# A change to a kernel

A Trainium2 kernel in Tile for eight cores. Each change is traced through the code before it is run; then its result is given, and at the end why.

## The inputs

From the reference program:

~~~python
kernel_name = 'mk_prb_d1_jaxref_r4_67fb46'
~~~

The reference program's inputs, by name, type and shape, before any split over the cores:

~~~text
L0_attn_x: bfloat16 [16, 512, 256]
L0_attn_Wq: bfloat16 [256, 256]
L0_attn_bq: bfloat16 [256]
L0_attn_Wk: bfloat16 [256, 256]
L0_attn_bk: bfloat16 [256]
L0_attn_Wv: bfloat16 [256, 256]
L0_attn_bv: bfloat16 [256]
L0_attn_Wo: bfloat16 [256, 256]
L0_attn_bo: bfloat16 [256]
L0_ffn_gate_weight: bfloat16 [16, 256]
L0_ffn_expert_up: bfloat16 [16, 256, 128]
L0_ffn_expert_down: bfloat16 [16, 128, 256]
L0_ffn_shared_up: bfloat16 [256, 512]
L0_ffn_shared_down: bfloat16 [512, 256]
~~~

## The kernel

This version passes the check below.

~~~python
import contextlib
import numpy as np
import concourse.bass as bass
from concourse import mybir
from concourse.libnrt import (
    PhysicalAddress,
    get_dma_mask_from_physical,
    logical_to_physical_core_id,
)
BF = mybir.dt.bfloat16
F32 = mybir.dt.float32
I32 = mybir.dt.int32
U16 = mybir.dt.uint16
ALU = mybir.AluOpType
ACT = mybir.ActivationFunctionType
AX = mybir.AxisListType
ENG = mybir.EngineType
N_CORES = 8
P = 128
H = 256
NT = 8
NB = 2
TPB = 4
E = 16
I = 128
PIECES = [(0, 2), (2, 4), (4, 6), (6, 7), (7, 8)]
def input_shard_spec():
    return {"L0_attn_x": (("core_a", "core_b", "hbm"), None, None)}
def _const_bf():
    r = np.zeros((P, 32), dtype=np.float32)
    for c in range(P):
        r[c, (127 - c) // 4] = 16.0 ** ((127 - c) % 4)
    return np.concatenate([np.eye(P, dtype=np.float32), r], axis=1)
def _const_f():
    tagb = (4 * (np.arange(P) // 32) * 0x1111).astype(np.float32)[:, None]
    idx = np.arange(4, dtype=np.float32)
    row = np.concatenate([3.0 - idx, idx]).astype(np.float32)
    bits = np.concatenate([3 - np.arange(4), 7 - np.arange(8)]).astype(np.int32).view(np.float32)
    row = np.concatenate([row, bits])
    return np.concatenate([tagb, np.tile(row[None, :], (P, 1))], axis=1).astype(np.float32)
def kernel(tc, ins, outs):
    nc = tc.nc
    out = outs[0]
    x = ins["L0_attn_x"]
    wq, wk, wv, wo = (ins["L0_attn_W" + c] for c in "qkvo")
    bq, bk, bv, bo = (ins["L0_attn_b" + c] for c in "qkvo")
    gate = ins["L0_ffn_gate_weight"]
    eup, edn = ins["L0_ffn_expert_up"], ins["L0_ffn_expert_down"]
    sup, sdn = ins["L0_ffn_shared_up"], ins["L0_ffn_shared_down"]
    cb_arr = _const_bf()
    cf_arr = _const_f()
    cb_d = nc.inline_tensor(cb_arr.astype(mybir.dt.np(BF)))
    cf_d = nc.inline_tensor(cf_arr)
    with contextlib.ExitStack() as es:
        wp = es.enter_context(tc.tile_pool(name="w", bufs=1))
        ap = es.enter_context(tc.tile_pool(name="a", bufs=1))
        rp = es.enter_context(tc.tile_pool(name="r", bufs=2))
        mp = es.enter_context(tc.tile_pool(name="mm", bufs=4, space=bass.MemoryType.PSUM))
        hp = es.enter_context(tc.tile_pool(name="ht", bufs=2, space=bass.MemoryType.PSUM))
        cp = es.enter_context(tc.tile_pool(name="acc", bufs=2, space=bass.MemoryType.PSUM))
        gath = ap.tile([P, N_CORES, NT, H], BF, name="gath")
        mine = ap.tile([P, NT, H], BF, name="mine")
        cc = es.enter_context(
            tc.collective(
                replica_groups=[list(range(N_CORES))], shared_outs=[gath[:]], sems=len(PIECES)
            )
        )
        es.enter_context(
            tc.manual_schedule(engines={ENG.PE, ENG.Activation, ENG.DVE, ENG.Pool, ENG.SP})
        )
        def mm(shape=(P, 512), dt=F32):
            return mp.tile(list(shape), dt, name="mm", tag="mm")
        def ht(shape=(P, 512), dt=F32):
            return hp.tile(list(shape), dt, name="ht", tag="ht")
        def acc(shape=(P, 512), dt=F32):
            return cp.tile(list(shape), dt, name="acc", tag="acc")
        xin = ap.tile([P, NT, H], BF, name="xin")
        cb = wp.tile([P, P + 32], BF, name="cb")
        cf = wp.tile([P, 21], F32, name="cf")
        wqn = wp.tile([P, 2, H], BF, name="wqn")
        wkn = wp.tile([P, 2, H], BF, name="wkn")
        won = wp.tile([P, 2, H], BF, name="won")
        wvn = wp.tile([P, 2, H], BF, name="wvn")
        gn = wp.tile([E + 1, H], BF, name="gn")
        brow = wp.tile([2, 2, H], BF, name="brow")
        bob = wp.tile([P, H], BF, name="bob")
        sun = wp.tile([P, 2, 512], BF, name="sun")
        sdw = wp.tile([P, 4, H], BF, name="sdw")
        wu = [wp.tile([P, 4, 512], BF, name=f"wu{k}") for k in range(2)]
        wd = wp.tile([P, 4, 4, H], BF, name="wd")
        def load_x(pr):
            b, n = divmod(2 * pr, TPB)
            nc.sync.dma_start(
                out=xin[:, 2 * pr : 2 * pr + 2, :],
                in_=x[b].rearrange("(p n) c -> p n c", n=TPB)[:, n : n + 2, :],
            )
        def load_w(e, dst, src):
            e.dma_start(out=dst[:], in_=src.rearrange("(k p) c -> p k c", p=P))
        nc.gpsimd.memset(brow[:], 1.0)
        load_x(0)
        nc.scalar.dma_start(out=cb[:], in_=cb_d[:, :])
        load_w(nc.scalar, wkn, wk)
        load_x(1)
        nc.sync.dma_start(out=gn[0:E, :], in_=gate[:, :])
        nc.sync.dma_start(out=gn[E : E + 1, :], in_=bv[None, :])
        load_w(nc.scalar, wqn, wq)
        load_x(2)
        load_x(3)
        nc.sync.dma_start(out=brow[0:1, 0, :], in_=bk[None, :])
        nc.sync.dma_start(out=brow[0:1, 1, :], in_=bq[None, :])
        nc.scalar.dma_start(out=cf[:], in_=cf_d[:, :])
        load_w(nc.sync, won, wo)
        load_w(nc.sync, wvn, wv)
        nc.sync.dma_start(out=bob[:], in_=bo[None, :].to_broadcast([P, H]))
        load_w(nc.sync, sun, sup)
        for k in range(2):
            nc.sync.dma_start(
                out=wu[k][:].rearrange("p b (m i) -> p (b m) i", m=4),
                in_=eup[:, k * P : (k + 1) * P, :].rearrange("e p i -> p e i"),
            )
        load_w(nc.sync, sdw, sdn)
        nc.sync.dma_start(
            out=wd[:].rearrange("p b m c -> p (b m) c"),
            in_=edn.rearrange("e p c -> p e c"),
        )
        ident = cb[:, 0:P]
        rmat = cb[:, P : P + 32]
        tagb = cf[:, 0:1]
        lohi = cf[:, 1:9]
        gidx = cf[:, 5:9]
        gbits = cf[:, 9:13].bitcast(I32)
        sbits = cf[:, 13:21].bitcast(I32)
        ones = wp.tile([P, P], BF, name="ones")
        nc.vector.memset(ones[:], 1.0)
        warm = wp.tile([P, 512], BF, name="warm")
        nc.vector.memset(warm[:], 1.0)
        neg1 = wp.tile([P, 1], F32, name="neg1")
        nc.vector.memset(neg1[:], -1.0)
        mhalf = wp.tile([P, 2], F32, name="mhalf")
        nc.gpsimd.memset(mhalf[:], -0.5)
        dmy = wp.tile([P, 1], F32, name="dmy")
        nc.scalar.activation(dmy[:], neg1[:], ACT.Exp)
        def warmup(n):
            wps = ht()
            for _ in range(n):
                nc.tensor.matmul(wps[:], ones[:], warm[:], start=True, stop=True)
        warmup(6)
        def transpose_w(src, name):
            ps = acc((P, 2, H), BF)
            for k in range(2):
                for o in range(2):
                    nc.tensor.transpose(
                        ps[:, k, o * P : (o + 1) * P], src[:, o, k * P : (k + 1) * P], ident
                    )
            dst = wp.tile([P, 2, H], BF, name=name)
            nc.scalar.copy(dst[:], ps[:])
            return dst
        st = ap.tile([P, NT, 6], F32, name="st")
        mv = ap.tile([P, NT, 2], F32, name="mv")
        vpe = ap.tile([P, NT], F32, name="vpe")
        rstd = ap.tile([P, NT], F32, name="rstd")
        nmr = ap.tile([P, NT], F32, name="nmr")
        xn = ap.tile([P, NT, H], BF, name="xn")
        xb = ap.tile([P, NT, H], F32, name="xb")
        xT = [ap.tile([P, 2, TPB * P], BF, name=f"xT{b}") for b in range(NB)]
        ke = ap.tile([P, NT, H], BF, name="ke")
        kf = ap.tile([P, NT, H], BF, name="kf")
        kps = {}
        def xTt(t, k):
            b, n = divmod(t, TPB)
            return xT[b][:, k, n * P : (n + 1) * P]
        def stats(p):
            for t in (2 * p, 2 * p + 1):
                nc.vector.bn_stats(st[:, t, :], xin[:, t, :])
            for t in (2 * p, 2 * p + 1):
                nc.vector.bn_aggr(mv[:, t, :], st[:, t, :])
            sl = slice(2 * p, 2 * p + 2)
            nc.vector.tensor_scalar(vpe[:, sl], mv[:, sl, 1], 1e-5, None, ALU.add)
            nc.gpsimd.tensor_tensor(rstd[:, sl], vpe[:, sl], mhalf[:], ALU.pow)
        def apply(p):
            t0, t1 = 2 * p, 2 * p + 1
            nc.vector.scalar_tensor_tensor(
                nmr[:, t1 : t1 + 1], mv[:, t1, 0:1], -1.0, rstd[:, t1 : t1 + 1], ALU.mult, ALU.mult
            )
            nc.vector.tensor_scalar(
                xn[:, t0, :], xin[:, t0, :], mv[:, t0, 0:1], rstd[:, t0 : t0 + 1],
                ALU.subtract, ALU.mult,
            )
            nc.scalar.activation(
                xn[:, t1, :], xin[:, t1, :], ACT.Identity,
                bias=nmr[:, t1 : t1 + 1], scale=rstd[:, t1 : t1 + 1],
            )
        lps = acc((P, NT, E))
        def transpose_x(p):
            tp = ht((P, 2, 2, P), BF)
            b, n0 = divmod(2 * p, TPB)
            for n in range(2):
                for k in range(2):
                    nc.tensor.transpose(
                        tp[:, k, n, :], xn[:, 2 * p + n, k * P : (k + 1) * P], ident
                    )
            nc.scalar.copy(
                xT[b][:, :, n0 * P : (n0 + 2) * P], tp[:].rearrange("p k n c -> p k (n c)")
            )
        def logits(p):
            for t in (2 * p, 2 * p + 1):
                for k in range(2):
                    nc.tensor.matmul(
                        lps[:, t, :], xTt(t, k), gT[:, k, 0:E], start=(k == 0), stop=(k == 1)
                    )
        def k_mm(p):
            ps = mm((P, 2, H))
            for n in range(2):
                for k in range(2):
                    nc.tensor.matmul(
                        ps[:, n, :], xTt(2 * p + n, k), wkT[:, k, :], start=(k == 0), stop=False
                    )
                nc.tensor.matmul(ps[:, n, :], ones[0:2, :], brow[:, 0, :], start=False, stop=True)
            kps[p] = ps
        def k_exp(p):
            nc.scalar.activation(ke[:, 2 * p : 2 * p + 2, :], kps[p][:], ACT.Exp, bias=neg1[:])
        def k_fin(p):
            sl = slice(2 * p, 2 * p + 2)
            nc.vector.scalar_tensor_tensor(
                kf[:, sl, :].rearrange("p n c -> p (n c)"),
                ke[:, sl, :].rearrange("p n c -> p (n c)"), 1.0,
                kps[p][:].rearrange("p n c -> p (n c)"), ALU.min, ALU.max,
            )
        stats(0)
        stats(1)
        gps = ht((P, 2, 32), BF)
        for k in range(2):
            nc.tensor.transpose(
                gps[:, k, 0 : E + 1], gn[:, k * P : (k + 1) * P], ident[0 : E + 1, 0 : E + 1]
            )
        gT = wp.tile([P, 2, E + 1], BF, name="gT")
        wkT = transpose_w(wkn, "wkT")
        nc.scalar.copy(gT[:], gps[:, :, 0 : E + 1])
        apply(0)
        transpose_x(0)
        logits(0)
        stats(2)
        apply(1)
        k_mm(0)
        transpose_x(1)
        logits(1)
        wqT = transpose_w(wqn, "wqT")
        stats(3)
        apply(2)
        k_mm(1)
        transpose_x(2)
        logits(2)
        apply(3)
        k_mm(2)
        k_exp(0)
        transpose_x(3)
        logits(3)
        k_exp(1)
        k_fin(0)
        k_fin(1)
        k_mm(3)
        T = NT
        ex = ap.tile([P, T * E], F32, name="ex")
        nc.scalar.activation(ex[:], lps[:].rearrange("p t e -> p (t e)"), ACT.Exp, scale=-1.0)
        e1 = ap.tile([P, T * E], F32, name="e1")
        nc.vector.tensor_scalar(e1[:], ex[:], 1e30, 1.0, ALU.min, ALU.add)
        sc = ap.tile([P, T * E], F32, name="sc")
        nc.vector.reciprocal(sc[:], e1[:])
        s5 = sc[:].rearrange("p (x a b) -> p x a b", a=2, b=2)
        mx = ap.tile([P, T * 4, 2], F32, name="mx")
        u = ap.tile([P, T * 4, 2], F32, name="u")
        nc.vector.tensor_tensor(mx[:], s5[:, :, :, 0], s5[:, :, :, 1], ALU.max)
        nc.vector.tensor_tensor(u[:], s5[:, :, :, 0], s5[:, :, :, 1], ALU.add)
        t1 = ap.tile([P, T * 4], F32, name="t1")
        nc.vector.tensor_tensor(t1[:], mx[:, :, 0], mx[:, :, 1], ALU.add)
        u1 = ap.tile([P, T * 4], F32, name="u1")
        nc.vector.tensor_tensor(u1[:], u[:, :, 0], u[:, :, 1], ALU.max)
        gs = ap.tile([P, T, 4], F32, name="gs")
        nc.vector.tensor_tensor(gs[:].rearrange("p t g -> p (t g)"), t1[:], u1[:], ALU.max)
        gk = ap.tile([P, T, 4], F32, name="gk")
        nc.vector.scalar_tensor_tensor(
            gk[:].bitcast(I32), gs[:].bitcast(I32), -4,
            gbits.unsqueeze(1).to_broadcast([P, T, 4]), ALU.bitwise_and, ALU.bitwise_or,
        )
        gt = ap.tile([P, T, 4, 4], F32, name="gt")
        nc.vector.tensor_tensor(
            gt[:], gk[:].unsqueeze(2).to_broadcast([P, T, 4, 4]),
            gk[:].unsqueeze(3).to_broadcast([P, T, 4, 4]), ALU.is_gt,
        )
        cnt = ap.tile([P, T, 4], F32, name="cnt")
        nc.vector.tensor_reduce(cnt[:], gt[:], AX.X, ALU.add)
        pr = ap.tile([P, T, 2, 4], F32, name="pr")
        for j in range(2):
            nc.vector.scalar_tensor_tensor(
                pr[:, :, j], cnt[:], 1.5,
                lohi[:, 4 * j : 4 * j + 4].unsqueeze(1).to_broadcast([P, T, 4]),
                ALU.is_lt, ALU.mult,
            )
        G = ap.tile([P, T, 2], F32, name="G")
        nc.vector.tensor_reduce(G[:], pr[:], AX.X, ALU.max)
        nc.vector.tensor_scalar(G[:, :, 0], G[:, :, 0], -1.0, 3.0, ALU.mult, ALU.add)
        rr = ap.tile([P, T * 2, 32], BF, name="rr")
        nc.vector.tensor_tensor(
            rr[:],
            rmat.unsqueeze(1).to_broadcast([P, T * 2, 32]),
            G[:].rearrange("p t j -> p (t j)").unsqueeze(2).to_broadcast([P, T * 2, 32]),
            ALU.mult,
        )
        tags = ap.tile([P, T, 2, 32], U16, name="tags")
        def make_tags():
            tps = ht()
            nc.tensor.matmul(
                tps[:], ones[:], rr[:].rearrange("p a q -> p (a q)"), start=True, stop=True
            )
            nc.scalar.activation(
                tags[:].rearrange("p t j q -> p (t j q)"), tps[:], ACT.Identity, bias=tagb
            )
        qT = [ap.tile([P, 2, TPB * P], BF, name=f"qT{b}") for b in range(NB)]
        qps, qes = {}, {}
        def q_mm(i):
            b, o = divmod(i, 2)
            ps = acc() if i < 2 else ht()
            for k in range(2):
                nc.tensor.matmul(
                    ps[:], wqT[:, k, o * P : (o + 1) * P], xT[b][:, k, :], start=(k == 0), stop=False
                )
            nc.tensor.matmul(
                ps[:], brow[:, 1, o * P : (o + 1) * P], warm[0:2, :], start=False, stop=True
            )
            qps[i] = ps
        def q_exp(i):
            qes[i] = ap.tile([P, TPB * P], BF, name=f"qe{i}")
            nc.scalar.activation(qes[i][:], qps[i][:], ACT.Exp, bias=neg1[:])
        def q_fin(i):
            b, o = divmod(i, 2)
            nc.vector.scalar_tensor_tensor(
                qT[b][:, o, :], qes[i][:], 1.0, qps[i][:], ALU.min, ALU.max
            )
        k_exp(2)
        k_exp(3)
        k_fin(2)
        k_fin(3)
        woT = transpose_w(won, "woT")
        q_mm(0)
        q_mm(1)
        q_mm(2)
        q_mm(3)
        for i in range(4):
            q_exp(i)
        bvr = wp.tile([P, 2, P], BF, name="bvr")
        wvo = wp.tile([P, 2, H], BF, name="wvo")
        bvo = wp.tile([P, H], F32, name="bvo")
        def fold_wvo():
            for k in range(2):
                nc.vector.tensor_copy(bvr[:, k, :], gT[:, k, E : E + 1].to_broadcast([P, P]))
            vps = mm((P, 2, H))
            for hh in range(2):
                for k in range(2):
                    nc.tensor.matmul(
                        vps[:, hh, :], wvn[:, k, hh * P : (hh + 1) * P], woT[:, k, :],
                        start=(k == 0), stop=(k == 1),
                    )
            nc.scalar.copy(wvo[:], vps[:])
            bps = mm((P, H))
            for k in range(2):
                nc.tensor.matmul(bps[:], bvr[:, k, :], woT[:, k, :], start=(k == 0), stop=(k == 1))
            nc.scalar.copy(bvo[:], bps[:])
        hs = [ap.tile([P, 4, TPB * P], BF, name=f"hs{b}") for b in range(NB)]
        def shared_up(b, f):
            ps = mm()
            for k in range(2):
                nc.tensor.matmul(
                    ps[:], sun[:, k, f * P : (f + 1) * P], xT[b][:, k, :],
                    start=(k == 0), stop=(k == 1),
                )
            nc.scalar.activation(hs[b][:, f, :], ps[:], ACT.Silu)
        mt = [ap.tile([P, 2, H + 2], BF, name=f"mt{b}") for b in range(NB)]
        gsbs, kss = {}, {}
        def kv_g(b):
            gp = mm((P, 2, H))
            for hh in range(2):
                for n in range(TPB):
                    t = b * TPB + n
                    nc.tensor.matmul(
                        gp[:, hh, :], xn[:, t, hh * P : (hh + 1) * P], kf[:, t, :],
                        start=(n == 0), stop=(n == TPB - 1),
                    )
            gsb = rp.tile([P, 2, H], BF, name="gsb")
            nc.scalar.copy(gsb[:], gp[:])
            kp = mm((P, 2))
            for dh in range(2):
                for n in range(TPB):
                    t = b * TPB + n
                    nc.tensor.matmul(
                        kp[:, dh : dh + 1], kf[:, t, dh * P : (dh + 1) * P], ones[:, 0:1],
                        start=(n == 0), stop=(n == TPB - 1),
                    )
            ks = rp.tile([P, 2], F32, name="ks")
            nc.scalar.copy(ks[:], kp[:])
            gsbs[b], kss[b] = gsb, ks
        def kv_m(b):
            gsb, ks = gsbs[b], kss[b]
            mps = mm((P, 2, H))
            for dh in range(2):
                for k in range(2):
                    nc.tensor.matmul(
                        mps[:, dh, :], gsb[:, k, dh * P : (dh + 1) * P], wvo[:, k, :],
                        start=(k == 0), stop=(k == 1),
                    )
            for dh in range(2):
                nc.vector.scalar_tensor_tensor(
                    mt[b][:, dh, 0:H], bvo[:], ks[:, dh : dh + 1], mps[:, dh, :], ALU.mult, ALU.add
                )
            nc.vector.tensor_scalar(mt[b][:, :, H], ks[:], 1e-6, None, ALU.add)
        he, hTs = {}, {}
        def up(t):
            h = rp.tile([P, 8, I], BF, name="he", tag="he", bufs=4)
            for j in range(2):
                ps = mm()
                for k in range(2):
                    nc.tensor.matmul_sparse(
                        ps[:], xTt(t, k), tags[:, t, j, :], wu[k][:],
                        start=(k == 0), stop=(k == 1),
                    )
                nc.scalar.activation(
                    h[:, 4 * j : 4 * j + 4, :].rearrange("p m i -> p (m i)"), ps[:], ACT.Silu
                )
            he[t] = h
        def attn(t):
            b, n = divmod(t, TPB)
            ps = mm((P, H + 1))
            for dh in range(2):
                nc.tensor.matmul(
                    ps[:], qT[b][:, dh, n * P : (n + 1) * P], mt[b][:, dh, 0 : H + 1],
                    start=(dh == 0), stop=(dh == 1),
                )
            rz = rp.tile([P, 1], F32, name="rz")
            nc.vector.reciprocal(rz[:], ps[:, H : H + 1])
            nc.vector.scalar_tensor_tensor(
                xb[:, t, :], ps[:, 0:H], rz[:], xb[:, t, :], ALU.mult, ALU.add
            )
        def turn(t):
            hT = rp.tile([P, 8, P], BF, name="hT", tag="hT", bufs=3)
            for j in range(2):
                ps = ht((P, 4, P))
                for m in range(4):
                    s = 4 * j + m
                    nc.tensor.matmul(ps[:, m, :], he[t][:, s, :], dg[:, t, s, :], start=True, stop=True)
                if j == 0:
                    nc.vector.tensor_copy(hT[:, 0:4, :], ps[:])
                else:
                    nc.scalar.copy(hT[:, 4:8, :], ps[:])
            hTs[t] = hT
        def down(t):
            b, n = divmod(t, TPB)
            o = acc((P, H))
            for f in range(4):
                nc.tensor.matmul(
                    o[:], hs[b][:, f, n * P : (n + 1) * P], sdw[:, f, :], start=(f == 0), stop=False
                )
            for j in range(2):
                for m in range(4):
                    nc.tensor.matmul_sparse(
                        o[:], hTs[t][:, 4 * j + m, :], tags[:, t, j, :], wd[:, :, m, :],
                        start=False, stop=(j == 1 and m == 3),
                    )
            nc.vector.tensor_tensor(mine[:, t, :], o[:], xb[:, t, :], ALU.add)
        for t in range(T):
            nc.gpsimd.tensor_tensor(xb[:, t, :], xin[:, t, :], bob[:], ALU.add)
        fold_wvo()
        for i in range(4):
            shared_up(0, i)
        kv_g(0)
        make_tags()
        kv_g(1)
        oh = ap.tile([P, T, 2, 4], F32, name="oh")
        nc.vector.tensor_tensor(
            oh[:],
            G[:].unsqueeze(3).to_broadcast([P, T, 2, 4]),
            gidx.unsqueeze(1).unsqueeze(1).to_broadcast([P, T, 2, 4]),
            ALU.is_equal,
        )
        pj = ap.tile([P, T, 2, 4, 4], F32, name="pj")
        smg = sc[:].rearrange("p (t g m) -> p t m g", g=4, m=4)
        for j in range(2):
            nc.vector.tensor_tensor(
                pj[:, :, j], oh[:, :, j, :].unsqueeze(2).to_broadcast([P, T, 4, 4]), smg, ALU.mult
            )
        c8 = ap.tile([P, T, 8], F32, name="c8")
        nc.vector.tensor_reduce(
            c8[:], pj[:].rearrange("p t j m g -> p t (j m) g"), AX.X, ALU.add
        )
        k8 = ap.tile([P, T, 8], F32, name="k8")
        nc.vector.scalar_tensor_tensor(
            k8[:].bitcast(I32), c8[:].bitcast(I32), -8,
            sbits.unsqueeze(1).to_broadcast([P, T, 8]), ALU.bitwise_and, ALU.bitwise_or,
        )
        top = ap.tile([P, T, 8], F32, name="top")
        for t in range(T):
            nc.vector.max(top[:, t, :], k8[:, t, :])
        msk = ap.tile([P, T, 8], F32, name="msk")
        nc.vector.tensor_tensor(
            msk[:], k8[:], top[:, :, 3:4].to_broadcast([P, T, 8]), ALU.is_ge
        )
        wsel = ap.tile([P, T, 8], F32, name="wsel")
        nc.vector.tensor_tensor(wsel[:], msk[:], k8[:], ALU.mult)
        ssum = ap.tile([P, T], F32, name="ssum")
        nc.vector.tensor_reduce(ssum[:], top[:, :, 0:4], AX.X, ALU.add)
        nc.vector.tensor_scalar(ssum[:], ssum[:], 1e-20, None, ALU.add)
        rs = ap.tile([P, T], F32, name="rs")
        nc.vector.reciprocal(rs[:], ssum[:])
        cw = ap.tile([P, T, 8], BF, name="cw")
        nc.vector.scalar_tensor_tensor(
            cw[:], wsel[:], 2.5, rs[:].unsqueeze(2).to_broadcast([P, T, 8]), ALU.mult, ALU.mult
        )
        dg = ap.tile([P, T, 8, P], BF, name="dg")
        for t in range(T):
            nc.gpsimd.tensor_tensor(
                dg[:, t],
                ident.unsqueeze(1).to_broadcast([P, 8, P]),
                cw[:, t, :].unsqueeze(2).to_broadcast([P, 8, P]),
                ALU.mult,
            )
        for i in range(4):
            q_fin(i)
        for i in range(4):
            shared_up(1, i)
        kv_m(0)
        kv_m(1)
        up(0)
        up(1)
        turn(0)
        for t in range(NT):
            if t + 2 < NT:
                up(t + 2)
            attn(t)
            if t + 1 < NT:
                turn(t + 1)
            down(t)
        ov = out.rearrange("(r b) (p n) c -> b p r n c", b=NB, n=TPB)
        for arm in tc.SwitchCoreId([ENG.Pool, ENG.SP], n=128):
            lg = arm.logical
            base = lg - lg % N_CORES
            rank = lg % N_CORES
            root = logical_to_physical_core_id(base, 0)
            pa = PhysicalAddress.from_phys(root)
            def mask_of(r):
                return get_dma_mask_from_physical(logical_to_physical_core_id(base + r, 0), root)
            if rank == 0:
                cc.wait_entry_barrier(synchronizes=[gath[:]])
                incs = sum(bin(mask_of(r)).count("1") for r in range(1, N_CORES))
                for q, (t0, t1) in enumerate(PIECES):
                    b, n0 = divmod(t0, TPB)
                    n1 = n0 + t1 - t0
                    nc.sync.dma_start(out=ov[b, :, 0, n0:n1, :], in_=mine[:, t0:t1, :])
                    cc.wait_inc(cc.sems[q], incs, acquire=[gath[:]])
                    nc.sync.dma_start(
                        out=ov[b, :, 1:N_CORES, n0:n1, :], in_=gath[:, 1:N_CORES, t0:t1, :]
                    )
            else:
                for q, (t0, t1) in enumerate(PIECES):
                    cc.remote_dma(
                        gath[:, rank, t0:t1, :], mine[:, t0:t1, :],
                        remote_sem=cc.sems[q], pid=pa.pnc, routing_id=pa.rid,
                        dma_engine_mask=mask_of(rank),
                    )
~~~

## The check

Each version is built for the chip and then run in the instruction-level simulator with its race detector on. The run must end, and the outputs must be finite and agree with the reference within bounds. A version can fail by a data race, a semaphore race, a deadlock, NaN or inf, wrong values, a read of memory that it has not written, or a refusal by the build. The simulator fills memory that was never written with NaN and refuses most reads of bytes that still belong to an earlier tile. Tile gives a tile its slot at its first write; tiles of one tag take their slots in the order in which the code first writes them, while other ready work may be reordered; a deadlock over slots is found when the kernel is built. The race detector takes semaphore waits and drains, with what follows from them, as order. Queue order serves between TensorE's matmuls and transposes, except in the row-tile case below; on another engine it does not order a compute instruction's write after an earlier compute instruction's read, whatever the distance. It also counts as data races, when nothing orders them, two engines on one PSUM bank and 32-partition quadrant, reads included; two matmuls from different row tiles of one tiling mode into one bank and quadrant; and two Pool instructions in which different Q7 cores both read or both write the same 16 partitions, the cores being counted from each operand's start partition. A wait on an engine's compute instruction covers its earlier compute instructions. Most reads of SBUF or PSUM bytes last written under another tensor's name are refused, padding included.

## Change 1, to the kernel above

~~~diff
--- before.py
+++ after.py
@@ -58,11 +58,15 @@
         mp = es.enter_context(tc.tile_pool(name="mm", bufs=4, space=bass.MemoryType.PSUM))
         hp = es.enter_context(tc.tile_pool(name="ht", bufs=2, space=bass.MemoryType.PSUM))
         cp = es.enter_context(tc.tile_pool(name="acc", bufs=2, space=bass.MemoryType.PSUM))
-        gath = ap.tile([P, N_CORES, NT, H], BF, name="gath")
+        gath = [
+            ap.tile([P, N_CORES, t1 - t0, H], BF, name=f"gath{q}") for q, (t0, t1) in enumerate(PIECES)
+        ]
         mine = ap.tile([P, NT, H], BF, name="mine")
         cc = es.enter_context(
             tc.collective(
-                replica_groups=[list(range(N_CORES))], shared_outs=[gath[:]], sems=len(PIECES)
+                replica_groups=[list(range(N_CORES))],
+                shared_outs=[g[:] for g in gath],
+                sems=len(PIECES),
             )
         )
         es.enter_context(
@@ -81,44 +85,44 @@
         wkn = wp.tile([P, 2, H], BF, name="wkn")
         won = wp.tile([P, 2, H], BF, name="won")
         wvn = wp.tile([P, 2, H], BF, name="wvn")
-        gn = wp.tile([E + 1, H], BF, name="gn")
+        gn = wp.tile([E, H], BF, name="gn")
+        bvn = wp.tile([1, H], BF, name="bvn")
         brow = wp.tile([2, 2, H], BF, name="brow")
         bob = wp.tile([P, H], BF, name="bob")
         sun = wp.tile([P, 2, 512], BF, name="sun")
         sdw = wp.tile([P, 4, H], BF, name="sdw")
         wu = [wp.tile([P, 4, 512], BF, name=f"wu{k}") for k in range(2)]
         wd = wp.tile([P, 4, 4, H], BF, name="wd")
-        def load_x(pr):
-            b, n = divmod(2 * pr, TPB)
+        def load_x(t0, t1):
+            b, n = divmod(t0, TPB)
             nc.sync.dma_start(
-                out=xin[:, 2 * pr : 2 * pr + 2, :],
-                in_=x[b].rearrange("(p n) c -> p n c", n=TPB)[:, n : n + 2, :],
-            )
-        def load_w(e, dst, src):
-            e.dma_start(out=dst[:], in_=src.rearrange("(k p) c -> p k c", p=P))
+                out=xin[:, t0:t1, :],
+                in_=x[b].rearrange("(p n) c -> p n c", n=TPB)[:, n : n + t1 - t0, :],
+            )
+        def load_w(dst, src):
+            nc.sync.dma_start(out=dst[:], in_=src.rearrange("(k p) c -> p k c", p=P))
         nc.gpsimd.memset(brow[:], 1.0)
-        load_x(0)
-        nc.scalar.dma_start(out=cb[:], in_=cb_d[:, :])
-        load_w(nc.scalar, wkn, wk)
-        load_x(1)
-        nc.sync.dma_start(out=gn[0:E, :], in_=gate[:, :])
-        nc.sync.dma_start(out=gn[E : E + 1, :], in_=bv[None, :])
-        load_w(nc.scalar, wqn, wq)
-        load_x(2)
-        load_x(3)
-        nc.sync.dma_start(out=brow[0:1, 0, :], in_=bk[None, :])
-        nc.sync.dma_start(out=brow[0:1, 1, :], in_=bq[None, :])
-        nc.scalar.dma_start(out=cf[:], in_=cf_d[:, :])
-        load_w(nc.sync, won, wo)
-        load_w(nc.sync, wvn, wv)
+        nc.gpsimd.dma_start(out=brow[0:1, 0, :], in_=bk[None, :])
+        nc.gpsimd.dma_start(out=brow[0:1, 1, :], in_=bq[None, :])
+        load_x(0, 2)
+        nc.sync.dma_start(out=cb[:], in_=cb_d[:, :])
+        load_x(2, 4)
+        load_w(wkn, wk)
+        load_x(4, 8)
+        nc.sync.dma_start(out=gn[:], in_=gate[:, :])
+        load_w(wqn, wq)
+        nc.sync.dma_start(out=cf[:], in_=cf_d[:, :])
+        load_w(won, wo)
+        load_w(wvn, wv)
+        load_w(sun, sup)
+        nc.sync.dma_start(out=bvn[:], in_=bv[None, :])
         nc.sync.dma_start(out=bob[:], in_=bo[None, :].to_broadcast([P, H]))
-        load_w(nc.sync, sun, sup)
         for k in range(2):
             nc.sync.dma_start(
                 out=wu[k][:].rearrange("p b (m i) -> p (b m) i", m=4),
                 in_=eup[:, k * P : (k + 1) * P, :].rearrange("e p i -> p e i"),
             )
-        load_w(nc.sync, sdw, sdn)
+        load_w(sdw, sdn)
         nc.sync.dma_start(
             out=wd[:].rearrange("p b m c -> p (b m) c"),
             in_=edn.rearrange("e p c -> p e c"),
@@ -140,20 +144,23 @@
         nc.gpsimd.memset(mhalf[:], -0.5)
         dmy = wp.tile([P, 1], F32, name="dmy")
         nc.scalar.activation(dmy[:], neg1[:], ACT.Exp)
-        def warmup(n):
-            wps = ht()
+        wps = acc()
+        def fill(n):
             for _ in range(n):
                 nc.tensor.matmul(wps[:], ones[:], warm[:], start=True, stop=True)
-        warmup(6)
-        def transpose_w(src, name):
-            ps = acc((P, 2, H), BF)
+        fill(7)
+        def transpose_w(src, name, eng, bank=ht):
+            ps = bank((P, 2, H), BF)
             for k in range(2):
                 for o in range(2):
                     nc.tensor.transpose(
                         ps[:, k, o * P : (o + 1) * P], src[:, o, k * P : (k + 1) * P], ident
                     )
             dst = wp.tile([P, 2, H], BF, name=name)
-            nc.scalar.copy(dst[:], ps[:])
+            if eng is nc.vector:
+                eng.tensor_copy(dst[:], ps[:])
+            else:
+                eng.copy(dst[:], ps[:])
             return dst
         st = ap.tile([P, NT, 6], F32, name="st")
         mv = ap.tile([P, NT, 2], F32, name="mv")
@@ -199,9 +206,16 @@
                     nc.tensor.transpose(
                         tp[:, k, n, :], xn[:, 2 * p + n, k * P : (k + 1) * P], ident
                     )
-            nc.scalar.copy(
-                xT[b][:, :, n0 * P : (n0 + 2) * P], tp[:].rearrange("p k n c -> p k (n c)")
-            )
+            xps[p] = tp
+        xps = {}
+        def copy_xT(p, eng):
+            b, n0 = divmod(2 * p, TPB)
+            dst = xT[b][:, :, n0 * P : (n0 + 2) * P]
+            src = xps[p][:].rearrange("p k n c -> p k (n c)")
+            if eng is nc.vector:
+                eng.tensor_copy(dst, src)
+            else:
+                eng.copy(dst, src)
         def logits(p):
             for t in (2 * p, 2 * p + 1):
                 for k in range(2):
@@ -228,37 +242,41 @@
             )
         stats(0)
         stats(1)
-        gps = ht((P, 2, 32), BF)
+        wkT = transpose_w(wkn, "wkT", nc.scalar)
+        fill(2)
+        gps = ht((P, 2, E), BF)
         for k in range(2):
-            nc.tensor.transpose(
-                gps[:, k, 0 : E + 1], gn[:, k * P : (k + 1) * P], ident[0 : E + 1, 0 : E + 1]
-            )
-        gT = wp.tile([P, 2, E + 1], BF, name="gT")
-        wkT = transpose_w(wkn, "wkT")
-        nc.scalar.copy(gT[:], gps[:, :, 0 : E + 1])
+            nc.tensor.transpose(gps[:, k, :], gn[:, k * P : (k + 1) * P], ident[0:E, 0:E])
+        gT = wp.tile([P, 2, E], BF, name="gT")
+        nc.scalar.copy(gT[:], gps[:])
+        fill(1)
         apply(0)
         transpose_x(0)
-        logits(0)
+        copy_xT(0, nc.scalar)
+        fill(2)
         stats(2)
         apply(1)
+        transpose_x(1)
+        copy_xT(1, nc.scalar)
+        logits(0)
         k_mm(0)
-        transpose_x(1)
-        logits(1)
-        wqT = transpose_w(wqn, "wqT")
         stats(3)
         apply(2)
+        transpose_x(2)
+        copy_xT(2, nc.scalar)
+        logits(1)
         k_mm(1)
-        transpose_x(2)
+        wqT = transpose_w(wqn, "wqT", nc.vector)
+        apply(3)
+        transpose_x(3)
+        k_exp(0)
+        copy_xT(3, nc.vector)
         logits(2)
-        apply(3)
+        fill(1)
+        logits(3)
         k_mm(2)
-        k_exp(0)
-        transpose_x(3)
-        logits(3)
-        k_exp(1)
+        k_mm(3)
         k_fin(0)
-        k_fin(1)
-        k_mm(3)
         T = NT
         ex = ap.tile([P, T * E], F32, name="ex")
         nc.scalar.activation(ex[:], lps[:].rearrange("p t e -> p (t e)"), ACT.Exp, scale=-1.0)
@@ -319,7 +337,7 @@
         qps, qes = {}, {}
         def q_mm(i):
             b, o = divmod(i, 2)
-            ps = acc() if i < 2 else ht()
+            ps = ht() if i < 2 else acc()
             for k in range(2):
                 nc.tensor.matmul(
                     ps[:], wqT[:, k, o * P : (o + 1) * P], xT[b][:, k, :], start=(k == 0), stop=False
@@ -336,23 +354,25 @@
             nc.vector.scalar_tensor_tensor(
                 qT[b][:, o, :], qes[i][:], 1.0, qps[i][:], ALU.min, ALU.max
             )
-        k_exp(2)
-        k_exp(3)
-        k_fin(2)
-        k_fin(3)
-        woT = transpose_w(won, "woT")
-        q_mm(0)
-        q_mm(1)
-        q_mm(2)
-        q_mm(3)
+        for p in range(1, 4):
+            k_exp(p)
+        for i in range(4):
+            q_mm(i)
         for i in range(4):
             q_exp(i)
+        for p in range(1, 4):
+            k_fin(p)
+        woT = transpose_w(won, "woT", nc.vector, mm)
         bvr = wp.tile([P, 2, P], BF, name="bvr")
         wvo = wp.tile([P, 2, H], BF, name="wvo")
         bvo = wp.tile([P, H], F32, name="bvo")
         def fold_wvo():
+            rps = mm((P, 2, P))
             for k in range(2):
-                nc.vector.tensor_copy(bvr[:, k, :], gT[:, k, E : E + 1].to_broadcast([P, P]))
+                nc.tensor.matmul(
+                    rps[:, k, :], bvn[:, k * P : (k + 1) * P], ones[0:1, :], start=True, stop=True
+                )
+            nc.vector.tensor_copy(bvr[:], rps[:])
             vps = mm((P, 2, H))
             for hh in range(2):
                 for k in range(2):
@@ -360,11 +380,11 @@
                         vps[:, hh, :], wvn[:, k, hh * P : (hh + 1) * P], woT[:, k, :],
                         start=(k == 0), stop=(k == 1),
                     )
-            nc.scalar.copy(wvo[:], vps[:])
+            nc.vector.tensor_copy(wvo[:], vps[:])
             bps = mm((P, H))
             for k in range(2):
                 nc.tensor.matmul(bps[:], bvr[:, k, :], woT[:, k, :], start=(k == 0), stop=(k == 1))
-            nc.scalar.copy(bvo[:], bps[:])
+            nc.vector.tensor_copy(bvo[:], bps[:])
         hs = [ap.tile([P, 4, TPB * P], BF, name=f"hs{b}") for b in range(NB)]
         def shared_up(b, f):
             ps = mm()
@@ -547,20 +567,20 @@
             def mask_of(r):
                 return get_dma_mask_from_physical(logical_to_physical_core_id(base + r, 0), root)
             if rank == 0:
-                cc.wait_entry_barrier(synchronizes=[gath[:]])
+                cc.wait_entry_barrier(synchronizes=[g[:] for g in gath])
                 incs = sum(bin(mask_of(r)).count("1") for r in range(1, N_CORES))
                 for q, (t0, t1) in enumerate(PIECES):
                     b, n0 = divmod(t0, TPB)
                     n1 = n0 + t1 - t0
                     nc.sync.dma_start(out=ov[b, :, 0, n0:n1, :], in_=mine[:, t0:t1, :])
-                    cc.wait_inc(cc.sems[q], incs, acquire=[gath[:]])
+                    cc.wait_inc(cc.sems[q], incs, acquire=[gath[q][:]])
                     nc.sync.dma_start(
-                        out=ov[b, :, 1:N_CORES, n0:n1, :], in_=gath[:, 1:N_CORES, t0:t1, :]
+                        out=ov[b, :, 1:N_CORES, n0:n1, :], in_=gath[q][:, 1:N_CORES]
                     )
             else:
                 for q, (t0, t1) in enumerate(PIECES):
                     cc.remote_dma(
-                        gath[:, rank, t0:t1, :], mine[:, t0:t1, :],
+                        gath[q][:, rank], mine[:, t0:t1, :],
                         remote_sem=cc.sems[q], pid=pa.pnc, routing_id=pa.rid,
                         dma_engine_mask=mask_of(rank),
                     )
~~~

### Trace

1. The diff, hunk by hunk.
 - `gath` becomes five tiles `gath{q}` of [P, 8, t1-t0, H]. `shared_outs` lists all five, and the semaphores stay five.
 - `gn` shrinks to [16, H], and `bvn` [1, H] is new. `load_x(t0, t1)` has three calls. Most loads go on `nc.sync`, while the two `brow` rows go on `nc.gpsimd`.
 - `wps = acc()` is one tile that every `fill` writes. `transpose_w` takes an engine and a bank function.
 - `transpose_x` is split from `copy_xT`, through `xps`.
 - The prologue is reordered. `gps` and `gT` are [.., 2, 16].
 - `q_mm` 0 and 1 take `ht`; 2 and 3 take `acc`. `k_exp`, `k_fin` and `woT` move, and `woT` uses an `mm` bank.
 - `fold_wvo` builds `bvr` by matmul into `rps`, and its evacuations go to VectorE.
 - The tail uses `gath[q]`.

2. Receive tiles. The sizes are 8·2·256·2 = 8192 bytes for q = 0, 1, 2 and 4096 for q = 3, 4. They total 32 KiB, as before. For q = 0 a sender writes `gath[0][:, rank]`, [P, 2, 256], from `mine[:, 0:2]`. For q = 2 it writes from `mine[:, 4:6]`. For q = 4 it writes [P, 1, 256] from `mine[:, 7:8]`. Rank 0 reads `gath[q][:, 1:N_CORES]`, [P, 7, n, 256], into `ov[b, :, 1:N_CORES, n0:n1, :]`. For q = 4, divmod(7, 4) gives b = 1, n0 = 3, n1 = 4, so the shapes agree. Slot 0 of each tile is neither written nor read.

3. Does each read have its own wait? `cc.wait_inc(cc.sems[q], incs, acquire=[gath[q][:]])` precedes the read of that same tile. Each semaphore serves one piece, and `incs` sums the masks of ranks 1..7 as before. Senders of piece q raise only `sems[q]`. The entry barrier names all five tiles. No increment of another piece can meet a wait. The internals of `tc.collective` are not printed, but a list is what it took before. Closed.

4. Loads. `load_x(0, 2)` gives b = 0, n = 0, columns 0:2. `load_x(2, 4)` gives b = 0, n = 2, columns 2:4. `load_x(4, 8)` gives b = 1, n = 0, columns 0:4 into `xin[:, 4:8]`. All eight tiles are covered once. `cb`, `cf`, all weights, `gn`, `bvn` and `bob` each keep a load.

5. `brow`: `nc.gpsimd.memset(brow[:], 1.0)` is followed by two DMAs from the same engine onto partition 0. Does queue order have to carry that overwrite? No: the memset and DMAs are accesses to one tracked tile, so a semaphore is generated for the write after write. The DMAs write disjoint rows in the free dimension. Row 1 stays 1.0, which is the +1 that `neg1` takes back in the exponentials. The queue is legal for a plain copy.

6. `gn` and `gT`. The transposes take `gn[:, k*P:(k+1)*P]` [16, 128] with `ident[0:E, 0:E]` and write `gps[:, k, :]` [128, 16] in bf16. The Trainium skill's PSUM page says that a 2-byte transpose writes pairs. Sixteen is even and each run starts at byte 0 or 32, so each pair is an aligned word. The old 17-column read is gone, and `logits` uses `gT[:, k, 0:E]`, which is full width.

7. `bvr`. Out[p, c] = `bvn`[0, k·128+p] · 1, the same value as the old broadcast of `gT[:, k, E]`. Both operands start at partition 0 with K = 1. The two matmuls share a row tile and write columns 0:128 and 128:256 of one bank. The second `start=True` clears bits, not data, and neither half accumulates further. Multiplying by one is exact. `nc.vector.tensor_copy(bvr[:], rps[:])` reads 256 written columns.

8. Bank tag `acc`. The first-write order is `wps` (slot 0), `lps` at `logits(0)` (slot 1), q2 (slot 0), q3 (slot 1), then `down`. `wps` is last written by the `fill(1)` between `logits(2)` and `logits(3)`, earlier on TensorE than `q_mm(2)`; nothing reads it. `lps` is released by the `ex` activation, which needs `logits(3)`. ScalarE reaches `ex` after `k_exp(0)`, which needs only `k_mm(0)`. So `q_mm(3)` proceeds. The `lps` groups are opened and closed one t at a time, and the fills are in another bank, so no clear hits an open sum.

9. Tag `ht`: `wkT` 0, `gps` 1, tp0 0, tp1 1, tp2 0, `wqT` 1, tp3 0, q0 1, q1 0, `make_tags` 1. Waits by hand: tp0 needs the `wkT` copy (ScalarE); tp1 needs the `gT` copy; tp2 needs `copy_xT(0)`; `wqT` needs `copy_xT(1)`; tp3 needs `copy_xT(2)`; q0 needs the `wqT` copy on VectorE; q1 needs `copy_xT(3)` on VectorE. VectorE runs `wqT`'s copy before its part of `apply(3)`, and TensorE issues `wqT`'s transposes before tp3, so there is no cycle.

10. Does `make_tags` deadlock on q0? Its bank frees at `q_fin(0)`, later in the code. VectorE work before that is the fold copies, `oh` through `cw`, none of which reads `tags`. The fold copies need TensorE work issued before `make_tags`. `q_fin(0)` itself needs `q_exp(0)`, earlier on ScalarE than the tags activation. The wait is met. `turn(0)` then needs q1's bank, freed by `q_fin(1)`, and the tags activation frees the other; `down(0)` and `down(1)` need q2 and q3, freed by `q_fin(2)` and `q_fin(3)`. All precede them.

11. Tag `mm`: `k_mm` 0..3 in slots 0..3; `woT` 0, `rps` 1, `vps` 2, `bps` 3, `shared_up(0, 0..3)` 0..3, then `kv_g(0)` 0 and 1, `kv_g(1)` 2 and 3. `woT` needs `k_fin(0)`; `rps`, `vps`, `bps` need `k_fin(1..3)`. VectorE runs those three before `woT`'s copy, then `bvr`, `wvo`, `bvo`. `k_fin(1..3)` need `k_exp(1..3)`, which wait on nothing beyond `k_mm`. TensorE runs `q_mm` before `woT`, and no `q_mm` needs a `k_fin`. `vps` needs `woT`'s copy and `bps` needs `bvr`'s. `shared_up(0, 0)` needs `woT`'s copy. No ring forms.

12. PSUM sharing by engines. Could `k_exp` and `k_fin` read one bank together? `k_fin` reads `ke`, which `k_exp` writes, so they are ordered; `q_exp` and `q_fin` likewise through `qes`. VectorE reads of `tp` and `wqT` wait for the transposes, and later writers wait for the release. Nothing overlaps.

13. New VectorE copies. bf16 reads of PSUM are legal at element alignment, and all outputs are in SBUF. In `copy_xT(3)` source and destination are [P, 2, 256]. `xT[1]` gets half from ScalarE, half from VectorE, and `q_mm(2)` and `shared_up(1, f)` come after both. `bvo` and `wvo` are written and `kv_m` reads them later, with tracked dependencies. `eng is nc.vector` needs a stable engine object; the printed lines do not show it otherwise.

14. Names: `xps = {}` runs before the first `transpose_x(0)`, and `bank=ht` is defined above. The only SBUF growth is `bvn`, 512 bytes, so no sum is needed.

15. Weighing. No fault was found. The riskiest new access is `make_tags` writing the bank of q0, closed by `q_fin(0)`, which depends on nothing behind it. Next are the five receive tiles, closed by `acquire=[gath[q][:]]`. The forecast is a pass, the residue being the unseen collective code and the engine identity test.

Verdict before the run: it passes the check (chance of passing: 87 in 100).

### Result

The version passed the check.

## Why change 1 passed

A near version deadlocked:

~~~text
concourse.bass_interp.DeadlockException: Deadlock detected!
Tile ht_385 (needed by I-386, InstMatmult from kernel.py::156) is waiting for a slot of tag 'ht' (without tag= or offset=, a tile's tag is its name) of pool 'ht' (bufs=2); all of that tag's slots are held by ht_358, ht_362.
If the tiles on a line above must be live at the same time, raise bufs= for their tag or give some of them another tag.
Core 0, ins I-387, InstMatmult from kernel.py::156 deadlocked waiting for instruction I-386, InstMatmult from kernel.py::156 to start in instruction I-387
[cut]
~~~

From that version to this one:

~~~diff
--- before.py
+++ after.py
@@ -150,6 +150,6 @@
                 nc.tensor.matmul(wps[:], ones[:], warm[:], start=True, stop=True)
         fill(7)
-        def transpose_w(src, name, eng):
-            ps = ht((P, 2, H), BF)
+        def transpose_w(src, name, eng, bank=ht):
+            ps = bank((P, 2, H), BF)
             for k in range(2):
                 for o in range(2):
@@ -363,5 +363,5 @@
         for p in range(1, 4):
             k_fin(p)
-        woT = transpose_w(won, "woT", nc.vector)
+        woT = transpose_w(won, "woT", nc.vector, mm)
         bvr = wp.tile([P, 2, P], BF, name="bvr")
         wvo = wp.tile([P, 2, H], BF, name="wvo")
~~~

The tightest place is the slot of `woT`. `q_mm(0)` and `q_mm(1)` hold both slots of tag `ht` until `q_fin(0)` and `q_fin(1)`, which VectorE runs only after the `woT` copy and the fold copies. In the near version `woT` was `transpose_w(won, "woT", nc.vector)`, which took an `ht` slot. Its transposes waited for `q_fin`, and `q_fin` waited in VectorE's order behind the copy of those transposes.

The message shows the slot side of that ring: `ht_385`, needed by matmult I-386, finds both slots held by `ht_358` and `ht_362`. The message does not say whose these are, but the repair moves only the tile of `woT`, and the last two `ht` tiles first written before it are those of `q_mm(0)` and `q_mm(1)`. Counted from the near diff's header, line 156 is the `nc.tensor.transpose` in `transpose_w`.

The argument `mm` in `transpose_w(won, "woT", nc.vector, mm)` breaks the ring. The fifth `mm` tile reuses the slot of `kps[0]`, freed by `k_fin(0)`, which VectorE runs well before the `woT` copy.

In the kernel before the change, `transpose_w` used `acc` and `woT` came before `q_mm(0)`, so it did not queue behind the q tiles. The rule, that a tile waits for a released slot of its tag, comes from the message. The near version produced no program for a chip.

The trace in hindsight. The forecast was right. Step 11 decided it: it gives `woT` the `mm` slot freed by `k_fin(0)` and finds no ring. Step 10 gives the other half, that the q banks in `ht` free only at `q_fin`. Steps 3 and 13 left doubts on unprinted code, the internals of `tc.collective` and the engine identity test; the pass settles both for the simulator. Step 3 holds: `cc.wait_inc` by default executes nothing and holds this core's later accesses to its `acquire=` buffers, here `gath[q]`, the very tile then read.

To carry over. When a change moves a tile to another PSUM tag or past its users, list who holds that tag's slots at its first write, and check that no release sits on an engine behind work that needs the new tile.
